# A change to a kernel

A Trainium2 kernel in raw Bass. Each change is traced through the code before it is run; then its result is given, and at the end why.

## The inputs

From the reference program:

~~~python
kernel_name = 'mk_hybrid_d2_jaxref_r8_c81c25'
~~~

The reference program's inputs, by name, type and shape:

~~~text
L0_attn_a_h: float32 [4, 512, 128]
L0_attn_a_w_qc: float32 [128, 32]
L0_attn_a_w_qup: float32 [32, 512]
L0_attn_a_w_k: float32 [128, 64]
L0_attn_a_w_v: float32 [128, 64]
L0_attn_a_g_qnorm: float32 [64]
L0_attn_a_g_knorm: float32 [64]
L0_attn_a_w_gate: float32 [64, 3]
L0_attn_a_b_gate: float32 [3]
L0_attn_a_sink_logit: float32 [8]
L0_attn_a_w_out_group: float32 [2, 256, 64]
L0_attn_a_w_out: float32 [128, 128]
L0_attn_b_attn_mask: bool [128, 128]
L0_attn_b_Wq: float32 [128, 128]
L0_attn_b_bq: float32 [128]
L0_attn_b_Wk: float32 [128, 128]
L0_attn_b_bk: float32 [128]
L0_attn_b_Wv: float32 [128, 128]
L0_attn_b_bv: float32 [128]
L0_attn_b_Wo: float32 [128, 128]
L0_attn_b_bo: float32 [128]
L0_attn_b_ln1_g: float32 [128]
L0_attn_b_ln1_b: float32 [128]
L0_attn_b_W1: float32 [128, 512]
L0_attn_b_b1: float32 [512]
L0_attn_b_W2: float32 [512, 128]
L0_attn_b_b2: float32 [128]
L0_attn_b_ln2_g: float32 [128]
L0_attn_b_ln2_b: float32 [128]
L0_ffn_gate_w: float32 [8, 128]
L0_ffn_wi_gate: float32 [8, 512, 128]
L0_ffn_wi_up: float32 [8, 512, 128]
L0_ffn_wo: float32 [8, 128, 512]
L1_attn_a_Wk: float32 [128, 128]
L1_attn_a_Wv: float32 [128, 128]
L1_attn_a_Wr: float32 [128, 128]
L1_attn_a_Wo: float32 [128, 128]
L1_attn_a_spatial_decay: float32 [128]
L1_attn_a_spatial_first: float32 [128]
L1_attn_a_mix_k: float32 [128]
L1_attn_a_mix_v: float32 [128]
L1_attn_a_mix_r: float32 [128]
L1_attn_b_w_qkv: float32 [384, 128]
L1_attn_b_b_qkv: float32 [384]
L1_ffn_attention_mask: float32 [4, 1, 512, 512]
L1_ffn_position_ids: int32 [4, 512]
L1_ffn_router_w: float32 [128, 1]
L1_ffn_router_b: float32 [1]
L1_ffn_wq: float32 [128, 128]
L1_ffn_wk: float32 [128, 128]
L1_ffn_wv: float32 [128, 128]
L1_ffn_wo: float32 [128, 128]
L1_ffn_w1: float32 [128, 512]
L1_ffn_w2: float32 [512, 128]
L1_ffn_ln1: float32 [128]
L1_ffn_ln2: float32 [128]
~~~

## The kernel

This version passes the check below. Parts that the changes do not touch are left out, as marked.

~~~python
from contextlib import ExitStack
import numpy as np
import concourse.bass as bass
from concourse import mybir
ALU = mybir.AluOpType
ACT = mybir.ActivationFunctionType
AX = mybir.AxisListType.X
F32 = mybir.dt.float32
I32 = mybir.dt.int32
B, T, C = 4, 512, 128
P = 128
NC = T // P
A_H, A_D, A_CR = 8, 64, 32
A_NB = T // A_CR
A_WINDOW, A_QC, A_ROPE = 64, 32, 32
H, DH = 16, 8
F, E = 512, 8
# ... lines 18 to 20 left out
GROUP = 16
CHUNKS = B * T // P
TOP = 2
HOLD = TOP * CAPACITY
PIECES = HOLD // P
NEG = -1e30
PI_BELOW = 3.1415925
def split_two_pi():
    rest, parts = 2 * np.pi, []
    for bits in (2.0 ** -8, 2.0 ** -19):
        parts.append(float(np.floor(rest / bits) * bits))
        rest -= parts[-1]
    return parts + [float(np.float32(rest))]
TWO_PI = split_two_pi()
def constants():
    p = np.arange(P)
# ... lines 37 to 42 stand in the diff
    k["same8"] = f(p[:, None] // DH == p[None, :] // DH)
    k["feature"] = f(p[:, None] % DH == np.arange(DH)[None, :])
    k["upto"] = f(p[:, None] <= p[None, :])
    half = A_ROPE // 2
    inv = (np.float32(1.0) / np.float32(10000.0) ** (np.arange(half, dtype=np.float32) * np.float32(2.0) / np.float32(A_ROPE))).astype(np.float32)
    ang = np.arange(T, dtype=np.float32)[:, None] * inv[None, :]
    cos, sin = np.cos(ang), np.sin(ang)
    c64, s64 = np.ones((A_D, T), np.float32), np.zeros((A_D, T), np.float32)
    c64[:half], c64[half:2 * half] = cos.T, cos.T
    s64[:half], s64[half:2 * half] = -sin.T, sin.T
    k["rope_cos"], k["rope_sin"] = f(np.tile(c64, (2, 1))), f(np.tile(s64, (2, 1)))
    causal = np.zeros((P, T))
    causal[:, T - P:] = np.where(p[:, None] >= p[None, :], 0.0, NEG)
    k["causal"] = f(causal)
    d = (p[:, None] + P) - np.arange(2 * P)[None, :]
# ... lines 58 to 87 left out
    k["minus_half"] = f(np.full((P, NC), -0.5))
# ... lines 89 to 95 left out
def parameters(a):
# ... lines 97 to 120 left out
    wide = np.zeros((4, P, P), wog.dtype)
# ... lines 122 to 153 left out
class Steps:
    def __init__(self, sem, order, turns):
        self.sem, self.order, self.turns, self.seen = sem, order, turns, []
    def mark(self, name):
        if self.seen and name == self.seen[0]:
            self.seen = []
        assert name not in self.seen, name
        self.seen.append(name)
        return self.sem, self.unit
# ... lines 163 to 168 left out
    def end(self, turns=None):
        n = 1 if self.order is None else len(self.order)
        return self.sem, (self.turns if turns is None else turns) * (n * self.unit) + self.entered
# ... lines 172 to 175 left out
class Stage:
    def __init__(self, name, sem, plan, turns=B, lanes=()):
        self.name = name
        self.counters = {}
        for lane in lanes:
            order = None if plan is None else plan[name][lane]
            self.counters[lane] = LaneSteps(sem(f"{name}_{lane}"), order, turns)
            self.lanes = self.counters
        for engine in ("pe", "act", "dve", "pool", "dma"):
            kind = DmaSteps if engine == "dma" else Steps
            order = None if plan is None else plan[name][engine]
            if order is None or order:
                self.counters[engine] = kind(sem(f"{name}_{engine}"), order, turns)
# ... lines 189 to 191 left out
    def finished(self, e, turns=None):
        for c in self.counters.values():
            if c.order is None or c.order:
                e.wait_ge(*c.end(turns))
class Layer:
    turns = B
# ... lines 198 to 205 left out
class Norm(Layer):
    turns = 1
# ... lines 208 to 211 left out
        self.square = [M.sq, M.sd]
        self.cols = M.norm_cols
    def pe(self, e, M, L, b):
        for i in range(B + 2):
            if i < B:
                if i >= 2:
                    e.wait_ge(*L.dve(f"centred{i - 2}", 0))
                e.matmul(M.ps[i % 2][:, :], M.k("mean"), self.source(M)[:, i, :], start=True, stop=True).then_inc(*L.pe.mark(f"mean{i}"))
            if 1 <= i <= B:
                j = i - 1
                e.wait_ge(*L.act(f"square{j}", 0))
                if j >= 2:
                    e.wait_ge(*L.dve(f"var{j - 2}", 0))
                for c in range(NC):
                    mm = e.matmul(M.ps[2 + j % 2][:, c:c + 1], self.square[j % 2][:, c * P:(c + 1) * P], M.k("mean")[:, 0:1], start=True, stop=True)
                mm.then_inc(*L.pe.mark(f"var{j}"))
            if i >= 2:
                j = i - 2
                e.wait_ge(*L.pool(f"inv{j}", 0))
                if j >= 2:
                    e.wait_ge(*L.dve(f"norm{j - 2}", 0))
                for c in range(NC):
                    mm = e.transpose(M.ps[4 + j % 2][:, c * P:(c + 1) * P], self.inv(j)[:, c:c + 1].broadcast_to([P, P]), M.k("ident"))
                mm.then_inc(*L.pe.mark(f"inv{j}"))
    def var(self, i):
        return self.cols[:, NC * i:NC * (i + 1)]
    def inv(self, i):
        return self.cols[:, NC * (B + i):NC * (B + i + 1)]
    def act(self, e, M, L, b):
        for i in range(B):
            e.wait_ge(*L.dve(f"centred{i}", 0))
            if i >= 2:
                e.wait_ge(*L.pe(f"var{i - 2}", 0))
            e.activation(self.square[i % 2][:, :], M.hs[:, i, :], ACT.Square).then_inc(*L.act.mark(f"square{i}"))
    def pool(self, e, M, L, b):
        for i in range(B):
            e.wait_ge(*L.dve(f"var{i}", 0))
            e.tensor_tensor(self.inv(i), self.var(i), M.k("minus_half")[:, 0:NC], ALU.pow).then_inc(*L.pool.mark(f"inv{i}"))
    def dve(self, e, M, L, b):
        for i in range(B + 2):
            if i < B:
                e.wait_ge(*L.pe(f"mean{i}", 0))
                e.tensor_tensor(M.hs[:, i, :], self.source(M)[:, i, :], M.ps[i % 2][:, :], ALU.subtract).then_inc(*L.dve.mark(f"centred{i}"))
            if 1 <= i <= B:
                j = i - 1
                e.wait_ge(*L.pe(f"var{j}", 0))
                e.tensor_scalar(self.var(j), M.ps[2 + j % 2][:, 0:NC], 1e-5, None, ALU.add).then_inc(*L.dve.mark(f"var{j}"))
            if i >= 2:
                j = i - 2
                e.wait_ge(*L.pe(f"inv{j}", 0))
                if self.gain is None:
                    e.tensor_tensor(M.hs[:, j, :], M.hs[:, j, :], M.ps[4 + j % 2][:, :], ALU.mult).then_inc(*L.dve.mark(f"norm{j}"))
                else:
                    e.scalar_tensor_tensor(M.hs[:, j, :], M.hs[:, j, :], M.w(self.gain), M.ps[4 + j % 2][:, :], ALU.mult, ALU.mult)\
                        .then_inc(*L.dve.mark(f"norm{j}"))
                    e.wait_ge(*L.dve(f"norm{j}", 0))
                    self.shifted(e, M, j).then_inc(*L.dve.mark(f"shifted{j}"))
class Route(Layer):
    turns = 1
# ... lines 271 to 273 left out
    def pe(self, e, M, L, b):
        for i in range(CHUNKS):
            h = M.hs[:, i // NC, i % NC * P:(i % NC + 1) * P]
            mm = e.matmul(M.ps[0][:, i * E:(i + 1) * E], h, M.w("e_gate"), start=True, stop=True)
        mm.then_inc(*L.pe.mark("logits"))
        for i in range(CHUNKS):
            h = M.hs[:, i // NC, i % NC * P:(i % NC + 1) * P]
            mm = e.transpose(M.ps[4 + i // NC][:, i % NC * P:(i % NC + 1) * P], h, M.k("ident"))
            if i % NC == NC - 1:
                mm.then_inc(*L.pe.mark(f"turned{i // NC}"))
    def act(self, e, M, L, b):
        for i in range(B):
            e.wait_ge(*L.pe(f"turned{i}", 0))
            e.activation(self.h_tok[:, i, :], M.ps[4 + i][:, :], ACT.Copy).then_inc(*L.act.mark(f"h_tok{i}"))
    def dve(self, e, M, L, b):
        e.wait_ge(*L.pe("logits", 0))
        e.tensor_copy(self.lg, M.ps[0][:, 0:CHUNKS * E]).then_inc(*L.dve.mark("lg"))
class Experts(Layer):
    needs_experts = True
    turns = 1
    lanes = ("scatter", "load0", "load1", "store0", "store1") + tuple(f"fetch{b}" for b in range(B))
    def __init__(self, M):
# ... lines 296 to 299 left out
        at = [0]
# ... lines 301 to 335 left out
    def pool(self, e, M, L, b):
        e.wait_ge(M.slots_cleared, 16)
        e.wait_ge(*L.dve("scatter_i", 0))
        for i in range(TOP * CHUNKS):
            e.indirect_dma_start(M.D["slots"], bass.IndirectOffsetOnAxis(self.scatter_i[:, i:i + 1], 0), self.h_tok[:, i % CHUNKS, :], None)\
                .then_inc(*L.counters["scatter"].mark(f"scatter{i}"))
        e.wait_ge(*L.dve("gather_i", 0))
        e.wait_ge(*L.counters["store0"].end())
        e.wait_ge(*L.counters["store1"].end())
        for c in range(CHUNKS):
            for k in range(TOP):
                i = k * CHUNKS + c
                e.indirect_dma_start(self.fetched[:, k, c, :], None, M.D["slots_out"], bass.IndirectOffsetOnAxis(self.gather_i[:, i:i + 1], 0))\
                    .then_inc(*L.counters[f"fetch{c // NC}"].mark(f"fetch{i}"))
# ... lines 350 to 419 left out
    def dve(self, e, M, L, b):
        wide = lambda a: a.unsqueeze(2).broadcast_to([P, CHUNKS, E])
        rank = M.k("expert_rank").unsqueeze(1).broadcast_to([P, CHUNKS, E])
        def step(name, ins, wait=True):
            ins.then_inc(*L.dve.mark(name))
            if wait:
                e.wait_ge(*L.dve(name, 0))
# ... lines 427 to 486 left out
        def residual(bb):
            e.wait_ge(*L.pe(f"back{bb}", 0))
            e.tensor_tensor(M.x[:, bb, :], M.x[:, bb, :], M.ps[bb][:, :], ALU.add).then_inc(*L.dve.mark(f"residual{bb}"))
        for bb in range(B):
# ... lines 491 to 494 left out
            for c in range(bb * NC, (bb + 1) * NC):
                e.wait_ge(*L.dve(f"first_result{c}", 0))
                ins = e.scalar_tensor_tensor(self.combined[:, c, :], self.fetched[:, 1, c, :], self.weight[:, 1, c:c + 1],
                                             self.combined[:, c, :], ALU.mult, ALU.add)
            ins.then_inc(*L.dve.mark(f"combined{bb}"))
# ... lines 500 to 502 left out
class Flow(Layer):
# ... lines 504 to 512 left out
        self.cols = M.small[:, 0:128]
# ... lines 514 to 516 left out
    def before(self, e, M, which, sem):
        if which == "dve":
            e.tensor_tensor_scan(M.sq[:, :], M.k("ones"), M.k("ones"), 0.0, ALU.mult, ALU.add).then_inc(sem, 1)
            e.wait_ge(sem, 1)
            e.reciprocal(self.inv_count, M.sq[:, :]).then_inc(sem, 1)
# ... lines 522 to 525 left out
    def pe(self, e, M, L, b):
        L.finished(e, b)
        e.wait_ge(*L.dve("norm", b))
        for n, w in enumerate(("f_Wq", "f_Wk", "f_Wv")):
            e.matmul(M.ps[2 + n][:, :], M.w(w), M.h[:, :], start=True, stop=True).then_inc(*L.pe.mark(f"proj{n}"))
        def head_sums(tag, base):
            for n, src in enumerate((self.da, self.db)):
                e.wait_ge(*L.dve(f"{tag}{n}", b))
                for c in range(NC):
                    at = base + 64 * n + H * c
# ... lines 536 to 558 left out
        def add(d):
            e.wait_ge(*L.dve(f"answer{d}", b))
            e.matmul(M.ps[4][:, :], M.k("ident"), self.answer[d % 3], start=(d == 0), stop=(d == DH - 1)).then_inc(*L.pe.mark(f"added{d}"))
# ... lines 562 to 576 left out
    def act(self, e, M, L, b):
        L.finished(e, b)
        for n, (dst, bias, fn) in enumerate(((self.q, "f_bq", ACT.Sigmoid), (self.k, "f_bk", ACT.Sigmoid), (self.v, "f_bv", ACT.Identity))):
            e.wait_ge(*L.pe(f"proj{n}", b))
            e.activation(dst[:, :], M.ps[2 + n][:, :], fn, bias=M.w(bias)).then_inc(*L.act.mark(("q", "k", "v")[n]))
        e.wait_ge(*L.dve("src", b))
        e.activation(self.rows[1].rearrange("p (h d) -> p h d", d=DH), self.sink_cols.unsqueeze(2).broadcast_to([P, NC * H, DH]), ACT.Sigmoid)\
            .then_inc(*L.act.mark("sink"))
        e.activation(self.src_cols, self.src_cols, ACT.Exp).then_inc(*L.act.mark("src"))
        e.wait_ge(*L.pe("sink_back", b))
        e.activation(self.sink, M.ps[6][:, :], ACT.Copy).then_inc(*L.act.mark("sink_row"))
    def dve(self, e, M, L, b):
        L.finished(e, b)
        e.tensor_copy(M.h[:, :], M.hs[:, b, :]).then_inc(*L.dve.mark("norm"))
        q, k, v, qe, ke, ca, cb, da, db = (x[:, :] for x in (self.q, self.k, self.v, self.qe, self.ke, self.ca, self.cb, self.da, self.db))
        eps, ones = self.eps, M.k("ones")
        def step(name, ins, wait=True):
            ins.then_inc(*L.dve.mark(name))
            if wait:
                e.wait_ge(*L.dve(name, b))
# ... lines 597 to 639 left out
        def run(d):
            e.wait_ge(*L.dve(f"product{d}", b))
            step(f"running{d}", e.tensor_tensor_scan(self.running[d % 3], ones, self.product[d % 3], 0.0, ALU.mult, ALU.add), False)
# ... lines 643 to 660 left out
        e.scalar_tensor_tensor(M.hs[:, b, :], M.ps[2][:, :], M.w("f_bo"), M.h[:, :], ALU.add, ALU.add).then_inc(*L.dve.mark("with_in"))
class FlowNorm(Norm):
    gain, shift = "f_ln1_g", "f_ln1_b"
    def source(self, M):
        return M.hs
    def shifted(self, e, M, i):
        return e.tensor_scalar(M.hs[:, i, :], M.hs[:, i, :], M.w(self.shift), None, ALU.add)
class FlowFeed(Layer):
    turns = 1
    def __init__(self, M):
        self.mid = [M.wide[:, NF * i:NF * (i + 1), :] for i in range(2)]
    def pe(self, e, M, L, b):
        def down(i):
            if i >= 2:
                e.wait_ge(*L.dve(f"with_ffn{i - 2}", 0))
            for f in range(NF):
                e.wait_ge(*L.act(f"gelu{i}_{f}", 0))
                mm = e.matmul(M.ps[4 + i % 2][:, :], M.w("f_W2")[:, f * P:(f + 1) * P], self.mid[i % 2][:, f, :], start=(f == 0), stop=(f == NF - 1))
            mm.then_inc(*L.pe.mark(f"down{i}"))
        for i in range(B):
            for f in range(NF):
                if i >= 1:
                    e.wait_ge(*L.act(f"gelu{i - 1}_{f}", 0))
                e.matmul(M.ps[f][:, :], M.w("f_W1")[:, f * P:(f + 1) * P], M.hs[:, i, :], start=True, stop=True).then_inc(*L.pe.mark(f"up{i}_{f}"))
            if i >= 1:
                down(i - 1)
        down(B - 1)
    def act(self, e, M, L, b):
        for i in range(B):
            if i >= 2:
                e.wait_ge(*L.pe(f"down{i - 2}", 0))
            for f in range(NF):
                e.wait_ge(*L.pe(f"up{i}_{f}", 0))
                e.activation(self.mid[i % 2][:, f, :], M.ps[f][:, :], ACT.Gelu, bias=M.w("f_b1")[:, f:f + 1]).then_inc(*L.act.mark(f"gelu{i}_{f}"))
    def dve(self, e, M, L, b):
        for i in range(B):
            e.wait_ge(*L.pe(f"down{i}", 0))
            e.scalar_tensor_tensor(M.hs[:, i, :], M.ps[4 + i % 2][:, :], M.w("f_b2"), M.hs[:, i, :], ALU.add, ALU.add)\
                .then_inc(*L.dve.mark(f"with_ffn{i}"))
class FlowOut(FlowNorm):
    gain, shift = "f_ln2_g", "f_ln2_b"
# ... lines 702 to 773 stand in the diff
        self.h_tok = t(0)
        self.onehot = t(1)[:, 0:NC * SLOTS].rearrange("p (c s) -> p c s", s=SLOTS)
        self.row, self.rest = t(4), t(5)
        self.unread = [t(2), t(3), M.sq[:, :], M.sd[:, :], M.xc[:, :], M.h2[:, :]] + [M.wide[:, 5 + i, :] for i in range(6)]
        self.masks = M.wide[:, 0:4, :]
        self.seen = M.wide[:, 4, 0:NC * SLOTS].rearrange("p (c s) -> p c s", s=SLOTS)
        self.weight, self.rank, self.tie, self.reach, self.kept = (s[:, 4 * i:4 * i + 4] for i in range(5))
        self.posf = s[:, 32:36]
        n = B * SLOTS
        self.xs_all, self.ws_all, self.angle_all, self.mask_all = t(6)[:, 0:n], t(6)[:, n:2 * n], t(7)[:, 0:n], t(7)[0:SLOTS, n:2 * n]
        self.slot_rows = M.wide[0:SLOTS, 16:20, :]
    def slots(self, a, b):
        return a.rearrange("p (b s) -> p b s", b=B)[:, b, :]
    def pe(self, e, M, L, b):
        S = SLOTS
        L.finished(e, b)
        e.wait_ge(*L.dve("norm", b))
        ident = M.k("ident")
# ... lines 792 to 794 left out
        for c in range(NC):
            mm = e.transpose(M.ps[3][:, c * P:(c + 1) * P], M.h[:, c * P:(c + 1) * P], ident)
        mm.then_inc(*L.pe.mark("h_tok"))
        e.wait_ge(*L.dve("weight", b))
        for c in range(NC):
            mm = e.transpose(M.ps[4][:, c * P:(c + 1) * P], self.weight[:, c:c + 1].broadcast_to([P, P]), ident)
# ... lines 801 to 804 left out
        for i, lhs in enumerate((lambda c: self.h_tok[:, c * P:(c + 1) * P], lambda c: self.posf[:, c:c + 1].broadcast_to([P, P]),
                                 lambda c: self.weight[:, c:c + 1].broadcast_to([P, P]))):
# ... lines 807 to 810 left out
        for c in range(NC):
            e.transpose(M.ps[7][:, c * P:(c + 1) * P], self.kept[:, c:c + 1].broadcast_to([P, P]), ident)
        for c in range(NC):
            mm = e.transpose(M.ps[6][0:S, c * P:(c + 1) * P], self.onehot[:, c, :], ident)
# ... lines 815 to 825 left out
    def act(self, e, M, L, b):
        S = SLOTS
        L.finished(e, b)
        e.dma_start(self.masks, M.D["mask"][:, bass.ts(b, 1), :, :].rearrange("p b c t -> p (b c) t")).then_inc(*L.dma.mark("mask"))
        e.wait_ge(*L.pe("h_tok", b))
        e.activation(self.h_tok, M.ps[3][:, :], ACT.Copy).then_inc(*L.act.mark("h_tok"))
        e.wait_ge(*L.pe("weight_row", b))
        e.activation(self.row, M.ps[4][:, :], ACT.Copy).then_inc(*L.act.mark("weight_row"))
        e.wait_ge(*L.pe("slot_rows", b))
        e.activation(self.slot_rows[:, b, :], M.ps[6][0:S, :], ACT.Copy).then_inc(*L.act.mark("slot_rows"))
        e.wait_ge(*L.pe("mask_rows", b))
        e.activation(self.seen.rearrange("p c s -> p (c s)"), M.ps[2][:, 0:NC * S], ACT.Copy).then_inc(*L.act.mark("mask_rows"))
    def dve(self, e, M, L, b):
        S = SLOTS
        L.finished(e, b)
        def step(name, ins, wait=True):
            ins.then_inc(*L.dve.mark(name))
            if wait:
                e.wait_ge(*L.dve(name, b))
        e.tensor_copy(M.h[:, :], M.hs[:, b, :]).then_inc(*L.dve.mark("norm"))
# ... lines 846 to 868 left out
        step("keep", e.tensor_tensor(self.rest, M.h[:, :], M.ps[7][:, :], ALU.mult))
# ... lines 870 to 872 left out
class DepthBlock(DepthPick):
    turns = 1
# ... lines 875 to 891 left out
        self.rsd, self.o = t(5)[:, 0:n], t(5)[:, n:2 * n]
# ... lines 893 to 895 left out
        self.mx, self.den = M.small[:, 64:96].rearrange("p (r h) -> p r h", h=H), M.small[:, 96:128].rearrange("p (r h) -> p r h", h=H)
        self.angles = M.h2[:, 0:n], M.h2[:, n:2 * n]
    def pe(self, e, M, L, b):
        S, N = SLOTS, self.N
        ident = M.k("ident")
        e.wait_ge(*L.act("sq1", 0))
        e.matmul(M.ps[4][:, 0:N], M.k("mean"), self.sq, start=True, stop=True).then_inc(*L.pe.mark("ms1"))
# ... lines 903 to 926 left out
        for r in range(self.PAIRS):
            for w in range(2):
                bb = 2 * r + w
                e.wait_ge(*L.act(f"prob_t{r}_1", 0))
# ... lines 931 to 938 left out
        e.matmul(M.ps[5][:, 0:N], M.k("mean"), self.sq, start=True, stop=True).then_inc(*L.pe.mark("ms2"))
# ... lines 940 to 957 left out
    def pool(self, e, M, L, b):
        e.wait_ge(*L.act("v", 0))
        for bb in range(B):
            of_pair = M.k("head_of_pair").rearrange("p (m h) -> p m h", h=H)
            e.tensor_tensor(self.v_pair[:, bb, :, :].rearrange("p m (h d) -> p m h d", d=DH), of_pair.unsqueeze(3).broadcast_to([P, H // 2, H, DH]),
                            self.v[:, bb * C:(bb + 1) * C].rearrange("p (h d) -> p h d", d=DH).unsqueeze(1).broadcast_to([P, H // 2, H, DH]), ALU.mult).then_inc(*L.pool.mark(f"v_pair{bb}"))
    def act(self, e, M, L, b):
        S, N = SLOTS, self.N
        e.activation(self.sq, self.xs_all, ACT.Square).then_inc(*L.act.mark("sq1"))
        e.wait_ge(*L.pe("ms1", 0))
        e.activation(self.sd, M.ps[4][:, 0:N], ACT.Sqrt, bias=M.k("eps6")).then_inc(*L.act.mark("sd1"))
        for bb in range(B):
            e.activation(self.mask2[bb % 2 * S:(bb % 2 + 1) * S, bb // 2, :], self.slots(self.mask_all, bb), ACT.Copy).then_inc(*L.act.mark(f"mask{bb}"))
# ... lines 971 to 974 left out
        e.activation(self.v[:, :], M.ps[6][:, :], ACT.Copy).then_inc(*L.act.mark("v"))
        for r in range(self.PAIRS):
            e.wait_ge(*L.dve(f"centred{r}", 0))
            p = self.prob[:, r, :, :].rearrange("p h s -> p (h s)")
            e.activation(p, p, ACT.Exp).then_inc(*L.act.mark(f"exp{r}"))
# ... lines 980 to 985 left out
        e.activation(self.o, M.ps[7][:, 0:N], ACT.Copy).then_inc(*L.act.mark("o"))
        e.wait_ge(*L.dve("x1", 0))
        e.activation(self.sq, self.x1, ACT.Square).then_inc(*L.act.mark("sq2"))
        e.wait_ge(*L.pe("ms2", 0))
        e.activation(self.sd, M.ps[5][:, 0:N], ACT.Sqrt, bias=M.k("eps6")).then_inc(*L.act.mark("sd2"))
# ... lines 991 to 994 left out
        e.activation(self.proc.rearrange("p b f -> p (b f)"), M.ps[6][0:S, :], ACT.Copy).then_inc(*L.act.mark("proc_tok"))
    def dve(self, e, M, L, b):
        S, N = SLOTS, self.N
        def step(name, ins, wait=True):
            ins.then_inc(*L.dve.mark(name))
            if wait:
                e.wait_ge(*L.dve(name, 0))
        cases = ((self.angles[0], self.a, 0.25), (self.angles[1], self.b2, 0.0))
        def both(name, make):
# ... lines 1004 to 1006 left out
        both("turns", lambda dst, tmp, quarter: e.tensor_scalar(tmp, self.angle_all, 1.0 / (2 * np.pi), quarter, ALU.mult, ALU.add))
# ... lines 1008 to 1024 left out
        for i, (x, y, dst) in enumerate(((self.a, self.b2, self.q), (self.c, self.d, self.kk))):
# ... lines 1026 to 1032 left out
        wide = lambda a: a.unsqueeze(2).broadcast_to([P, H, S])
        for r in range(self.PAIRS):
            banks = (0, 1) if r == 0 else (4, 5)
            e.wait_ge(*L.pe(f"scores{r}_1", 0))
# ... lines 1037 to 1057 left out
class TokenAttention(Layer):
# ... lines 1059 to 1063 left out
    def __init__(self, M):
# ... lines 1065 to 1068 left out
        tiles = [t(11), w[:, 16, :], w[:, 17, :], M.xc[:, :], M.h2[:, :], M.sd[:, :], M.sq[:, :], M.h[:, :]]
# ... lines 1070 to 1093 left out
    def pe(self, e, M, L, b):
# ... lines 1095 to 1127 left out
        for c in range(NC):
            for m in range(A_H // 2):
                at = (c % 2 * 4 + m) * 64
# ... lines 1131 to 1182 left out
    def square(self, M, u):
        return (M.sq, M.sd)[u % 2][:, :]
# ... lines 1185 to 1202 left out
    def act(self, e, M, L, b):
# ... lines 1204 to 1208 left out
        for dst, lo in ((self.v_even, 0), (self.v_odd, A_D)):
# ... lines 1210 to 1219 left out
        for n, (lo, hi) in enumerate(((0, 1), (1, 5))):
            e.activation(self.rms_wide[:, lo * T:hi * T].rearrange("p (s d) -> p s d", d=A_D),
                         self.rms[:, lo * 8:hi * 8].unsqueeze(2).broadcast_to([P, 8 * (hi - lo), A_D]), ACT.Copy).then_inc(*L.act.mark(f"rms_wide{n}"))
        e.wait_ge(*L.dve("gate_in", b))
        e.activation(self.g, self.g, ACT.Exp, scale=-1.0).then_inc(*L.act.mark("gate_exp"))
        e.wait_ge(*L.dve("comp_c", b))
        e.activation(self.comp, self.comp, ACT.Exp, scale=self.SCALE).then_inc(*L.act.mark("comp_exp"))
        n = len(self.STEPS)
        for s in range(n + self.TURN):
            if s == self.TURN:
                e.wait_ge(*L.pe("comp_t", b))
                e.activation(self.comp_t, M.ps[7][:, :], ACT.Copy).then_inc(*L.act.mark("comp_t"))
            for o in range(2):
                if s < n:
                    c, m = self.STEPS[s]
                    st, W, bw = self.stat[s % self.RING], (c + 1) * P, min(c + 1, 2) * P
                    e.wait_ge(*L.dve(f"bias{s}", b))
# ... lines 1237 to 1241 left out
                if s >= self.TURN:
# ... lines 1243 to 1247 left out
                    e.activation(self.prob_t[c % 2][:, 0:c + 1, o, m, :], M.ps[self.TURNED[(2 * r + o) % 3]][:, 0:(c + 1) * P].rearrange("p (j q) -> p j q", q=P),
                                 ACT.Copy).then_inc(*L.act.mark(f"turned{r}{'eo'[o]}"))
# ... lines 1250 to 1253 left out
        e.activation(M.sq[:, :], M.ps[0][:, :], ACT.Copy).then_inc(*L.act.mark("grouped"))
    def act_mix(self, e, M, L, b, c):
        e.wait_ge(*L.pe(f"values{c}", b))
        e.activation(self.mix[:, :, c * P:(c + 1) * P], M.ps[6][:, :].rearrange("p (m q) -> p m q", q=P), ACT.Copy).then_inc(*L.act.mark(f"mix{c}"))
    def dve(self, e, M, L, b):
        L.finished(e, b)
        def step(name, ins, wait=True):
            ins.then_inc(*L.dve.mark(name))
            if wait:
                e.wait_ge(*L.dve(name, b))
        e.tensor_copy(M.h[:, :], M.hs[:, b, :]).then_inc(*L.dve.mark("norm"))
        step("sink", e.tensor_scalar(self.sink, M.w("a_sink"), 1.0 / self.SCALE, None, ALU.mult), False)
        halves = [(slice(64 * o, 64 * o + 64), 32 * o) for o in range(2)]
        for rows, at in halves:
# ... lines 1268 to 1276 left out
        for u in range(5):
            dst, g = (self.k, "a_gk") if u == 0 else (self.q[u - 1], "a_gq")
# ... lines 1279 to 1288 left out
        seen = M.k("blocks_seen").rearrange("p (c n) -> p c n", n=A_NB)
# ... lines 1290 to 1297 left out
        wide = lambda a, n: a.unsqueeze(2).broadcast_to([P, NC * A_H, n])
# ... lines 1299 to 1366 left out
        step("residual", e.tensor_tensor(M.x[:, b, :], M.x[:, b, :], M.ps[1][:, :], ALU.add), False)
class BlockProject(Layer):
    turns = 1
    def __init__(self, M):
        self.rows = M.wide[:, 0:12, :].rearrange("p a t -> p (a t)").rearrange("p (c n) -> p c n", c=CHUNKS)
    def pe(self, e, M, L, b):
        for i in range(CHUNKS):
            if i >= 8:
                e.wait_ge(*L.dve(f"rows{i - 8}", 0))
            e.matmul(M.ps[i % 8][:, 0:3 * C], M.hs[:, i // NC, i % NC * P:(i % NC + 1) * P], M.w("b_w"), start=True, stop=True).then_inc(*L.pe.mark(f"qkv{i}"))
    def dve(self, e, M, L, b):
        for i in range(CHUNKS):
            e.wait_ge(*L.pe(f"qkv{i}", 0))
            e.tensor_tensor(self.rows[:, i, :], M.ps[i % 8][:, 0:3 * C], M.w("b_b"), ALU.add).then_inc(*L.dve.mark(f"rows{i}"))
# ... lines 1381 to 1384 left out
class BlockAttend(Layer):
    prepares = True
    turns = 1
# ... lines 1388 to 1393 left out
        self.mx, self.den = (M.small[:, 256 * i:256 * (i + 1)].rearrange("p (q h) -> p q h", h=H) for i in range(2))
# ... lines 1395 to 1409 left out
    def pool(self, e, M, L, b):
        for kind in ("score", "value"):
            if kind == "value":
                e.wait_ge(*L.dve("prob", b))
            for i in range(GROUP):
                if self.on_pool(i):
                    if i >= 4:
                        e.wait_ge(*L.dve(f"{kind}_sum{i - 4}", b))
                    self.product(e, kind, i).then_inc(*L.pool.mark(f"{kind}{i}"))
    def dve(self, e, M, L, b):
        def step(name, ins):
            ins.then_inc(*L.dve.mark(name))
            e.wait_ge(*L.dve(name, b))
        def products(kind):
            for i in range(GROUP):
# ... lines 1425 to 1428 left out
                if kind == "score":
                    ins = e.tensor_reduce(self.s[:, i, :, :], self.prod[i % 4].rearrange("p (k h d) -> p k h d", h=H, d=DH), AX, ALU.add)
                else:
                    ins = e.tensor_reduce(self.out[:, :, i, :], self.prod[i % 4].rearrange("p (k h d) -> p h d k", h=H, d=DH), AX, ALU.add)
                ins.then_inc(*L.dve.mark(f"{kind}_sum{i}"))
# ... lines 1434 to 1436 left out
        wide = lambda a: a.unsqueeze(2).broadcast_to([P, GROUP, GROUP, H])
        step("max", e.tensor_reduce(self.mx, over_k, AX, ALU.max))
        step("centred", e.tensor_tensor(self.s, self.s, wide(self.mx), ALU.subtract))
        e.wait_ge(*L.act("exp", b))
        step("sum", e.tensor_reduce(self.den, over_k, AX, ALU.add))
        step("inv", e.reciprocal(self.den, self.den))
        step("prob", e.tensor_tensor(self.s, self.s, wide(self.den), ALU.mult))
        products("value")
    def act(self, e, M, L, b):
        e.wait_ge(*L.dve("centred", b))
        flat = self.s.rearrange("p q k h -> p (q k h)")
        e.activation(flat, flat, ACT.Exp, scale=float(1.0 / np.sqrt(DH))).then_inc(*L.act.mark("exp"))
# ... lines 1449 to 1454 left out
class BlockMerge(Layer):
    turns = 1
    lanes = tuple(f"load{b}" for b in range(B))
    def __init__(self, M):
        self.rows = M.tiles[:, 0:B, :]
# ... lines 1460 to 1463 left out
    def pe(self, e, M, L, b):
        for i in range(B):
            e.wait_ge(*L.counters[f"load{i}"].end())
            for c in range(NC):
                mm = e.transpose(M.ps[i][:, c * P:(c + 1) * P], self.rows[:, i, c * P:(c + 1) * P], M.k("ident"))
            mm.then_inc(*L.pe.mark(f"turned{i}"))
    def dve(self, e, M, L, b):
        for i in range(B):
            e.wait_ge(*L.pe(f"turned{i}", 0))
            e.tensor_tensor(M.x[:, i, :], M.x[:, i, :], M.ps[i][:, :], ALU.add).then_inc(*L.dve.mark(f"residual{i}"))
class Memory:
    def __init__(self, nc, ctx, const_cols, param_cols):
        def sb(name, shape, dt=F32):
            return ctx.enter_context(nc.sbuf_tensor(name, shape, dt))
        self.const_cols, self.param_cols = const_cols, param_cols
        self.consts = sb("consts", [P, max(b for a, b in const_cols.values())])
        self.params = sb("params", [P, max(b for a, b in param_cols.values())])
        self.x = sb("x", [P, B, T])
        self.h = sb("h", [P, T])
        self.hs = sb("hs", [P, B, T])
        self.norm_cols = sb("norm_cols", [P, 2 * NC * B])
        self.h2 = sb("h2", [P, T])
        self.xc, self.sq, self.sd = (sb(n, [P, T]) for n in ("xc", "sq", "sd"))
        self.tiles = sb("tiles", [P, 12, T])
        self.wide = sb("wide", [P, 20, T])
        self.big = sb("big", [P, 9 * T])
        self.small = sb("small", [P, 640])
        self.expert_gate = sb("expert_gate", [P, E, F])
        self.expert_up = sb("expert_up", [P, E, F])
        self.expert_out = sb("expert_out", [P, E, NF, C])
        self.pos = sb("pos", [P, B * NC], I32)
        self.slot_index = sb("slot_index", [P, 2 * TOP * CHUNKS], I32)
        self.ps = [ctx.enter_context(nc.psum_tensor(f"bank{i}", [P, T], F32)) for i in range(8)]
    def k(self, name):
        a, b = self.const_cols[name]
        return self.consts[:, a:b]
    def w(self, name, rows=P):
        a, b = self.param_cols[name]
# ... lines 1502 to 1508 stand in the diff
    with ExitStack() as ctx:
        shared = []
        def sem(name):
            if plan is None and shared:
                return shared[0]
            shared.append(ctx.enter_context(nc.semaphore(name)))
            return shared[-1]
        M = Memory(nc, ctx, const_cols, param_cols)
        M.D = D
        loaded, experts_loaded, stored = sem("loaded"), sem("experts_loaded"), sem("stored")
        M.slots_cleared = sem("slots_cleared")
        layers, prepared = [], {}
        for n in LAYERS:
            for i, cls in enumerate(KINDS[n]):
                name = f"l{n}_{i}"
                layers.append((cls(M), Stage(name, sem, plan, cls.turns, cls.lanes)))
                prepared[name] = sem(f"{name}_prepared") if cls.prepares else None
        block = ctx.enter_context(nc.Block())
        def run(e, which):
            before = None
            for layer, L in layers:
                work = layer.parts()[which]
                if before is not None:
                    before.finished(e)
# ... lines 1533 to 1536 left out
                if work is not None:
                    if layer.needs_experts and which == "pe":
                        e.wait_ge(experts_loaded, 3 * 16)
                    if layer.turns == 1:
                        work(e, M, L, 0)
                    else:
                        with e.Fori(0, layer.turns) as b:
# ... lines 1544 to 1563 left out
        def _(sp):
# ... lines 1565 to 1570 left out
            sp.dma_start(D["slots"][0:E * HOLD, :].rearrange("(p n r) c -> p n (r c)", p=P, r=2), zeros.unsqueeze(1).broadcast_to([P, HOLD * E // P // 2, 2 * C])).then_inc(M.slots_cleared, 16)
# ... lines 1572 to 1574 left out
            last = run(sp, "sp")
# ... lines 1576 to 1580 left out
def kernel(**inputs):
# ... lines 1582 to 1584 left out
    def pack(named):
        cols, at = {}, 0
# ... lines 1587 to 1589 left out
        return np.ascontiguousarray(np.concatenate(list(named.values()), axis=1)), cols
# ... lines 1591 to 1617 left out
~~~

## The check

Each version is built for the chip and then run in the instruction-level simulator with its race detector on. The run must end, and the outputs must be finite and agree with the reference within bounds. A version can fail by a data race, a semaphore race, a deadlock, NaN or inf, wrong values, a read of memory that it has not written, or a refusal by the build. The simulator fills memory that was never written with NaN and refuses most reads of bytes that still belong to an earlier tile.

## Change 1, to the kernel above

~~~diff
--- before.py
+++ after.py
@@ -37,6 +37,8 @@
     f = lambda a: np.asarray(a, np.float32).reshape(P, -1)
     k = {}
     k["mean"] = f(np.full((P, P), 1.0 / C))
+    k["centre"] = f(np.eye(P) - 1.0 / C)
+    k["unshifted"] = f(p[:, None] >= C // 2)
     k["ident"] = f(np.eye(P))
     k["ones"] = f(np.ones((P, T)))
     k["head2"] = f(np.where(p[:, None] // 64 == np.arange(2)[None, :], 1.0 / 64, 0.0))
@@ -702,72 +704,170 @@
     def shifted(self, e, M, i):
         return e.scalar_tensor_tensor(M.x[:, i, :], M.hs[:, i, :], M.w(self.shift), M.x[:, i, :], ALU.add, ALU.add)
 class TimeMix(Layer):
+    turns = 1
+    Q = C // 4
+    NAMES = ("k", "r", "v")
     def __init__(self, M):
-        self.xx, self.xk, self.xv, self.xr, self.ek, self.eku, self.sr, self.v = (M.tile(i) for i in range(8))
-        self.sa, self.sb, self.t, self.den, self.num = (M.wide[:, i, :] for i in range(5))
-        self.one_less, self.cols = M.small[:, 0:3], M.small[:, 4:8]
-        self.decay = M.tile(8)
+        t, w = M.tile, M.wide
+        self.near = [t(0), t(1)]
+        self.ek, self.er = [t(2), t(3)], [t(4), t(5)]
+        both = M.tiles[:, 6:8, :].rearrange("p a t -> p (a t)")
+        self.here = {n: both[:, i * C:(i + 1) * C] for i, n in enumerate(self.NAMES)}
+        self.there = {n: both[0:2 * self.Q, (3 + i) * C:(4 + i) * C] for i, n in enumerate(self.NAMES)}
+        self.decay = t(8)
+        self.square = [t(9), t(10)]
+        self.ekv, self.den, self.inv = w[:, 0, :], w[:, 5, :], w[:, 6, :]
+        self.sa, self.sb = (w[:, i:i + 2, :].rearrange("p a t -> p (a t)")[:, 0:T + 1] for i in (1, 3))
+        self.num = [w[:, 7, :], w[:, 8, :]]
+        s = M.small
+        self.less, self.keep, self.cols = s[:, 0:3], s[:, 4:7], s[:, 8:10]
+        self.var, self.rsd = ([s[:, at + NC * i:at + NC * (i + 1)] for i in range(B)] for at in (16, 32))
     def pe(self, e, M, L, b):
-        L.finished(e, b)
-        for n, (w, s) in enumerate((("r_Wk", self.xk), ("r_Wv", self.xv), ("r_Wr", self.xr))):
-            e.wait_ge(*L.dve(f"mixed{n}", b))
-            e.matmul(M.ps[2 + n][:, :], M.w(w), s[:, :], start=True, stop=True).then_inc(*L.pe.mark(f"proj{n}"))
-        e.wait_ge(*L.dve("gated", b))
-        e.matmul(M.ps[5][:, :], M.w("r_Wo"), self.num, start=True, stop=True).then_inc(*L.pe.mark("out"))
+        def centre(i):
+            if i >= 2:
+                e.wait_ge(*L.dve(f"h{i - 2}", 0))
+            e.matmul(M.ps[i % 2][:, :], M.k("centre"), M.x[:, i, :], start=True, stop=True).then_inc(*L.pe.mark(f"centre{i}"))
+        def scale(i):
+            e.wait_ge(*L.act(f"square{i}", 0))
+            if i >= 1:
+                e.wait_ge(*L.dve(f"var{i - 1}", 0))
+            for c in range(NC):
+                mm = e.matmul(M.ps[3][:, c:c + 1], self.square[i % 2][:, c * P:(c + 1) * P], M.k("mean")[:, 0:1], start=True, stop=True)
+            mm.then_inc(*L.pe.mark(f"var{i}"))
+            e.wait_ge(*L.pool(f"rsd{i}", 0))
+            if i >= 1:
+                e.wait_ge(*L.dve(f"h{i - 1}", 0))
+            for c in range(NC):
+                mm = e.transpose(M.ps[2][:, c * P:(c + 1) * P], self.rsd[i][:, c:c + 1].broadcast_to([P, P]), M.k("ident"))
+            mm.then_inc(*L.pe.mark(f"scale{i}"))
+        def project(i):
+            e.wait_ge(*L.dve(f"h{i}", 0))
+            for n, bank in zip(self.NAMES, (4, 6, 5)):
+                if i == 0:
+                    e.wait_ge(*L.pool(f"here_{n}", 0))
+                else:
+                    e.wait_ge(*(L.dve(f"ekv{i - 1}", 0) if n == "v" else L.act(f"e{n}{i - 1}", 0)))
+                e.matmul(M.ps[bank][:, :], self.here[n], M.hs[:, i, :], start=True, stop=False)
+                if n == "k":
+                    e.wait_ge(*L.act(f"near{i}_1", 0))
+                if i == 0:
+                    e.wait_ge(*L.pool(f"there_{n}", 0))
+                e.matmul(M.ps[bank][:, :], self.there[n], self.near[i % 2][0:2 * self.Q, :], start=False, stop=True).then_inc(*L.pe.mark(f"{n}{i}"))
+        def out(i):
+            e.wait_ge(*L.dve(f"gated{i}", 0))
+            if i >= 1:
+                e.wait_ge(*L.dve(f"residual{i - 1}", 0))
+            e.matmul(M.ps[7][:, :], M.w("r_Wo"), self.num[i % 2], start=True, stop=True).then_inc(*L.pe.mark(f"out{i}"))
+        centre(0)
+        centre(1)
+        scale(0)
+        scale(1)
+        project(0)
+        for i in range(B):
+            if i + 2 < B:
+                centre(i + 2)
+            if i + 1 < B:
+                project(i + 1)
+            if i + 2 < B:
+                scale(i + 2)
+            out(i)
     def act(self, e, M, L, b):
-        L.finished(e, b)
-        e.activation(self.cols[:, 0:1], M.w("r_spatial_decay"), ACT.Exp, scale=1.0 / T).then_inc(*L.act.mark("decay_col"))
-        e.activation(self.cols[:, 1:2], M.w("r_spatial_first"), ACT.Copy, scale=1.0 / T).then_inc(*L.act.mark("first_col"))
-        e.wait_ge(*L.act("first_col", b))
-        e.wait_ge(*L.pe("proj0", b))
-        e.activation(self.ek[:, :], M.ps[2][:, :], ACT.Exp).then_inc(*L.act.mark("ek"))
-        e.activation(self.eku[:, :], M.ps[2][:, :], ACT.Exp, bias=self.cols[:, 1:2]).then_inc(*L.act.mark("eku"))
-        e.wait_ge(*L.pe("proj2", b))
-        e.activation(self.sr[:, :], M.ps[4][:, :], ACT.Sigmoid).then_inc(*L.act.mark("sr"))
+        def square(i):
+            e.wait_ge(*L.pe(f"centre{i}", 0))
+            if i >= 2:
+                e.wait_ge(*L.pe(f"var{i - 2}", 0))
+            e.activation(self.square[i % 2], M.ps[i % 2][:, :], ACT.Square).then_inc(*L.act.mark(f"square{i}"))
+        def exps(i):
+            for n, dst, sign in (("k", self.ek, 1.0), ("r", self.er, -1.0)):
+                e.wait_ge(*L.pe(f"{n}{i}", 0))
+                if i >= 2:
+                    e.wait_ge(*L.dve(f"both{i - 2}", 0))
+                bank = 4 if n == "k" else 6
+                e.activation(dst[i % 2], M.ps[bank][:, :], ACT.Exp, scale=sign).then_inc(*L.act.mark(f"e{n}{i}"))
+        def near(i):
+            Q = self.Q
+            e.wait_ge(*L.dve(f"h{i}", 0))
+            if i >= 2:
+                e.wait_ge(*L.pe(f"v{i - 2}", 0))
+            else:
+                e.wait_ge(*L.dve("zero1", 0))
+            e.activation(self.near[i % 2][0:Q, 1:T], M.hs[0:Q, i, 0:T - 1], ACT.Copy).then_inc(*L.act.mark(f"near{i}_0"))
+            e.activation(self.near[i % 2][Q:2 * Q, 0:T - 1], M.hs[Q:2 * Q, i, 1:T], ACT.Copy).then_inc(*L.act.mark(f"near{i}_1"))
+        e.activation(self.cols[:, 0:1], M.w("r_spatial_decay"), ACT.Exp, scale=1.0 / T).then_inc(*L.act.mark("decay"))
+        e.activation(self.cols[:, 1:2], M.w("r_spatial_first"), ACT.Exp, scale=1.0 / T).then_inc(*L.act.mark("first"))
+        square(0)
+        square(1)
+        near(0)
+        near(1)
+        for i in range(B):
+            exps(i)
+            if i >= 1 and i + 1 < B:
+                near(i + 1)
+            if i + 2 < B:
+                square(i + 2)
+    def pool(self, e, M, L, b):
+        Q = self.Q
+        def rsd(i):
+            e.wait_ge(*L.dve(f"var{i}", 0))
+            e.tensor_tensor(self.rsd[i], self.var[i], M.k("minus_half")[:, 0:NC], ALU.pow).then_inc(*L.pool.mark(f"rsd{i}"))
+        for i, n in enumerate(self.NAMES):
+            e.wait_ge(*L.dve(f"keep{i}", 0))
+            e.tensor_scalar(self.here[n], M.w(f"r_W{n}"), self.keep[:, i:i + 1], None, ALU.mult).then_inc(*L.pool.mark(f"here_{n}"))
+            e.tensor_scalar(self.there[n], M.w(f"r_W{n}")[0:2 * Q, :], self.less[0:2 * Q, i:i + 1], None, ALU.mult).then_inc(*L.pool.mark(f"there_{n}"))
+        for i in range(B):
+            rsd(i)
     def dve(self, e, M, L, b):
-        L.finished(e, b)
-        e.tensor_copy(M.h[:, :], M.hs[:, b, :]).then_inc(*L.dve.mark("norm"))
-        Q = C // 4
-        e.wait_ge(*L.dve("norm", b))
-        e.tensor_copy(self.xx[0:Q, 1:T], M.h[0:Q, 0:T - 1]).then_inc(*L.dve.mark("shift_a"))
-        e.memset(self.xx[0:Q, 0:1], 0.0).then_inc(*L.dve.mark("shift_b"))
-        e.tensor_copy(self.xx[Q:2 * Q, 0:T - 1], M.h[Q:2 * Q, 1:T]).then_inc(*L.dve.mark("shift_c"))
-        e.memset(self.xx[Q:2 * Q, T - 1:T], 0.0).then_inc(*L.dve.mark("shift_d"))
-        e.tensor_copy(self.xx[2 * Q:C, :], M.h[2 * Q:C, :]).then_inc(*L.dve.mark("shift_e"))
-        mixes = [M.w(n) for n in ("r_mix_k", "r_mix_v", "r_mix_r")]
-        for n, m in enumerate(mixes):
-            e.tensor_scalar(self.one_less[:, n:n + 1], m, -1.0, 1.0, ALU.mult, ALU.add).then_inc(*L.dve.mark(f"less{n}"))
-        e.wait_ge(*L.dve("less2", b))
-        for n, (m, s) in enumerate(zip(mixes, (self.xk, self.xv, self.xr))):
-            e.tensor_scalar(self.t, self.xx[:, :], self.one_less[:, n:n + 1], None, ALU.mult).then_inc(*L.dve.mark(f"other{n}"))
-            e.wait_ge(*L.dve(f"other{n}", b))
-            e.scalar_tensor_tensor(s[:, :], M.h[:, :], m, self.t, ALU.mult, ALU.add).then_inc(*L.dve.mark(f"mixed{n}"))
-            e.wait_ge(*L.dve(f"mixed{n}", b))
-        e.wait_ge(*L.act("decay_col", b))
-        e.tensor_scalar(self.decay[:, :], M.k("ones"), self.cols[:, 0:1], None, ALU.mult).then_inc(*L.dve.mark("decay"))
-        e.wait_ge(*L.dve("decay", b))
-        e.wait_ge(*L.act("ek", b))
-        e.wait_ge(*L.pe("proj1", b))
-        e.tensor_tensor(self.t, self.ek[:, :], M.ps[3][:, :], ALU.mult).then_inc(*L.dve.mark("ekv"))
-        e.wait_ge(*L.dve("ekv", b))
-        e.tensor_tensor_scan(self.sa, self.decay[:, :], self.t, 0.0, ALU.mult, ALU.add).then_inc(*L.dve.mark("scan_a"))
-        e.tensor_tensor_scan(self.sb, self.decay[:, :], self.ek[:, :], 0.0, ALU.mult, ALU.add).then_inc(*L.dve.mark("scan_b"))
-        e.wait_ge(*L.act("eku", b))
-        e.wait_ge(*L.dve("scan_b", b))
-        e.tensor_tensor(self.num, self.eku[:, :], M.ps[3][:, :], ALU.mult).then_inc(*L.dve.mark("num0"))
-        e.tensor_copy(self.den, self.eku[:, :]).then_inc(*L.dve.mark("den0"))
-        e.wait_ge(*L.dve("den0", b))
-        e.tensor_tensor(self.num[:, 1:T], self.num[:, 1:T], self.sa[:, 0:T - 1], ALU.add).then_inc(*L.dve.mark("num"))
-        e.tensor_tensor(self.den[:, 1:T], self.den[:, 1:T], self.sb[:, 0:T - 1], ALU.add).then_inc(*L.dve.mark("den"))
-        e.wait_ge(*L.dve("den", b))
-        e.reciprocal(self.t, self.den).then_inc(*L.dve.mark("inv"))
-        e.wait_ge(*L.dve("inv", b))
-        e.tensor_tensor(self.num, self.num, self.t, ALU.mult).then_inc(*L.dve.mark("wkv"))
-        e.wait_ge(*L.dve("wkv", b))
-        e.wait_ge(*L.act("sr", b))
-        e.tensor_tensor(self.num, self.num, self.sr[:, :], ALU.mult).then_inc(*L.dve.mark("gated"))
-        e.wait_ge(*L.pe("out", b))
-        e.tensor_tensor(M.x[:, b, :], M.x[:, b, :], M.ps[5][:, :], ALU.add).then_inc(*L.dve.mark("residual"))
+        def step(name, ins, wait=True):
+            ins.then_inc(*L.dve.mark(name))
+            if wait:
+                e.wait_ge(*L.dve(name, 0))
+        def var(i):
+            e.wait_ge(*L.pe(f"var{i}", 0))
+            step(f"var{i}", e.tensor_scalar(self.var[i], M.ps[3][:, 0:NC], 1e-5, None, ALU.add), False)
+        def normed(i):
+            e.wait_ge(*L.pe(f"scale{i}", 0))
+            step(f"centred{i}", e.tensor_copy(M.hs[:, i, :], M.ps[i % 2][:, :]))
+            step(f"h{i}", e.tensor_tensor(M.hs[:, i, :], M.hs[:, i, :], M.ps[2][:, :], ALU.mult), False)
+        def mixed(i):
+            ek, er, num = self.ek[i % 2], self.er[i % 2], self.num[i % 2]
+            e.wait_ge(*L.act(f"ek{i}", 0))
+            e.wait_ge(*L.pe(f"v{i}", 0))
+            step(f"scan_b{i}", e.tensor_tensor_scan(self.sb[:, 1:T + 1], self.decay, ek, 0.0, ALU.mult, ALU.add), False)
+            step(f"ekv{i}", e.tensor_tensor(self.ekv, ek, M.ps[5][:, :], ALU.mult))
+            step(f"scan_a{i}", e.tensor_tensor_scan(self.sa[:, 1:T + 1], self.decay, self.ekv, 0.0, ALU.mult, ALU.add), False)
+            e.wait_ge(*L.dve(f"scan_b{i}", 0))
+            step(f"den{i}", e.scalar_tensor_tensor(self.den, ek, self.cols[:, 1:2], self.sb[:, 0:T], ALU.mult, ALU.add))
+            e.wait_ge(*L.act(f"er{i}", 0))
+            step(f"both{i}", e.scalar_tensor_tensor(self.den, er, 1.0, self.den, ALU.add, ALU.mult))
+            step(f"inv{i}", e.reciprocal(self.inv, self.den), False)
+            if i >= 2:
+                e.wait_ge(*L.pe(f"out{i - 2}", 0))
+            step(f"num{i}", e.scalar_tensor_tensor(num, self.ekv, self.cols[:, 1:2], self.sa[:, 0:T], ALU.mult, ALU.add))
+            step(f"gated{i}", e.tensor_tensor(num, num, self.inv, ALU.mult), False)
+        def residual(i):
+            e.wait_ge(*L.pe(f"out{i}", 0))
+            step(f"residual{i}", e.tensor_tensor(M.x[:, i, :], M.x[:, i, :], M.ps[7][:, :], ALU.add), False)
+        mixes = [M.w(f"r_mix_{n}") for n in self.NAMES]
+        for i, m in enumerate(mixes):
+            step(f"less{i}", e.tensor_scalar(self.less[:, i:i + 1], m, -1.0, 1.0, ALU.mult, ALU.add))
+            step(f"keep{i}", e.scalar_tensor_tensor(self.keep[:, i:i + 1], self.less[:, i:i + 1], M.k("unshifted"), m, ALU.mult, ALU.add), False)
+        for i, s in enumerate((self.sa, self.sb)):
+            step(f"scan_zero{i}", e.memset(s[:, 0:1], 0.0), False)
+        for i, a in enumerate(self.near):
+            step(f"edge{i}", e.memset(a[0:self.Q, 0:1], 0.0), False)
+            step(f"zero{i}", e.memset(a[self.Q:2 * self.Q, T - 1:T], 0.0), False)
+        e.wait_ge(*L.act("first", 0))
+        step("decay", e.tensor_scalar(self.decay, M.k("ones"), self.cols[:, 0:1], None, ALU.mult), False)
+        var(0)
+        var(1)
+        normed(0)
+        normed(1)
+        for i in range(B):
+            mixed(i)
+            if i + 2 < B:
+                var(i + 2)
+                normed(i + 2)
+            residual(i)
 class DepthPick(Layer):
     def __init__(self, M):
         t, s = M.tile, M.small
@@ -1502,7 +1602,7 @@
         return self.params[0:rows, a:b]
     def tile(self, i):
         return self.tiles[:, i, :]
-KINDS = {1: [Norm, TokenAttention], 2: [Norm, Route, Experts], 3: [Norm, Flow, FlowNorm, FlowFeed, FlowOut], 4: [Norm, Route, Experts], 5: [Norm, TimeMix], 6: [Norm, DepthPick, DepthBlock],
+KINDS = {1: [Norm, TokenAttention], 2: [Norm, Route, Experts], 3: [Norm, Flow, FlowNorm, FlowFeed, FlowOut], 4: [Norm, Route, Experts], 5: [TimeMix], 6: [Norm, DepthPick, DepthBlock],
          7: [Norm, BlockProject, BlockAttend, BlockMerge], 8: [Norm, DepthPick, DepthBlock]}
 LAYERS = [1, 2, 3, 4, 5, 6, 7, 8]
 def program(nc, D, const_cols, param_cols, plan=None):
~~~

### Trace

1. Hunks in order.
 - `constants`: adds `k["centre"]` = I - 1/C, [128,128], and `k["unshifted"]`, [128,1].
 - `TimeMix`: becomes `turns = 1`, runs four batches in one pipeline, does its own norm, and gains a `pool` part. It touches tiles 0..10, `wide` 0..8, `M.small` columns 0..47, `M.hs`, `M.x`, all eight banks, and the stage's pe, act, dve and pool counters.
 - `KINDS[5]`: drops `Norm`.

2. Norm arithmetic. The old `Norm` on this path gave x minus its channel mean, times (var+1e-5)^-0.5. Now `centre` @ x gives x - mean in ps[0/1] (the matrix is symmetric). `Square` goes to tiles 9/10, four one-column matmuls fill ps[3][:,0:4], DVE adds 1e-5, Pool raises to `minus_half`, and the transposes spread it into ps[2]. The class attributes of the old `Norm` are left out, but `if self.gain is None` takes the plain multiply, and old `TimeMix` read `M.hs` directly. `FlowNorm` alone is printed with a gain and a shift. Nothing printed asks for a gain here.

3. Mix arithmetic. Old input: h*m + xx*(1-m), where xx is shifted in rows 0..31 and 32..63 and equals h above. `keep` = less*unshifted + m: for p<64 it is m, for p>=64 it is 1. `here` = W rows times `keep`; `there` = W[0:64] times `less`; `near` holds the two shifts. The sum matches. Names k, r, v go to banks 4, 6, 5, and `mixes` follows the same NAMES order, so index i pairs the right mix with the right W.

4. WKV arithmetic. `first` = exp(first/T), so ek*first = old eku. `sa[:,0]`=0 and the scan writes 1..512, so `sa[:,0:T]` is the exclusive sum. den = (ek*first+sb)*(1+er) with er=exp(-r), which folds in the sigmoid. The result is num/den. It matches.

5. Layout. `both` has 1024 columns; the last `there` ends at 768. `sa` uses wide 1..2 columns 0..512, `sb` wide 3..4, ekv 0, den 5, inv 6, num 7/8: disjoint. Small: less 0:3, keep 4:7, cols 8:10, var 16:32, rsd 32:48: disjoint.

6. Does any engine cycle exist? PE order: centre0, centre1, scale0, scale1, project0; then (centre2, project1, scale2, out0), (centre3, project2, scale3, out1), (project3, out2), out3. DVE: setup, var0, var1, normed0, normed1; then mixed0, var2, normed2, residual0; mixed1, var3, normed3, residual1; mixed2, residual2; mixed3, residual3. ACT: square0, square1, near0, near1; exps0, square2; exps1, near2, square3; exps2, near3; exps3.
 - scale1 needs dve var0 and h0; DVE reaches h0 after var1 and scale0, and var1's matmuls precede the h0 wait. Good.
 - project0 needs h0, near0_1 and the Pool weights; Pool needs only keep0..2.
 - project1: k1 needs ek0, which comes after near1, which needs h1, which needs scale1, already issued. v1 needs ekv0, which needs ek0 and v0.
 - scale2: square2 follows exps0 (k0, r0 done); var2 on DVE follows mixed0, which needs er0 only. normed2 needs scale2; out0 comes after it on PE and residual0 after it on DVE. Good.
 - Middle, i=1: k2 needs near2_1, which needs h2 and v0. v2 needs ekv1, reached after residual0, whose out0 is already issued. scale3 needs square3, after near2.
 - Last: k3 needs near3_1 (h3, v1, exps2). exps2 needs both0. v3 needs ekv2 after residual1, after out1. out3 needs gated3, and residual2 needs out2. No cycle.

7. Banks 0/1: can DVE's `centred{i}` copy meet ACT's square on one bank? The copy waits `scale{i}`; PE issued that after pool `rsd{i}`, after dve `var{i}`, after pe `var{i}`, after `square{i}`. That chain orders them. PE's centre2 waits h0, and h0 waits centred0; square0 is behind too. Closed.

8. Other banks. ps[3]: var matmul i+1 waits dve var{i}. ps[2]: scale{i} waits h{i-1}. ps[4]/ps[6]: next k/r waits ek/er. ps[5]: v{i+1} waits `ekv{i}`, its only reader. ps[7]: out{i} waits residual{i-1}. Each pair of accumulating matmuls is adjacent in its bank, the first `start=True`, and no other group opens there between them. The Trainium skill's PSUM page says a clear covers the bank and written quadrants; the ps[3] columns are single matmuls, so clearing bits loses no data. The K=64 operands both start at partition 0.

9. `near` edges: who writes column 0 of rows 0..31 and column 511 of rows 32..63? DVE `edge` and `zero` memsets. ACT waits `zero1` before near0/near1 and PE waits `near{i}_1`, so PE is behind the memsets. near2 waits pe `v0`, the last reader of `near[0]` in k, r, v order, and writes only the interior, so the zeros remain.

10. DVE against itself. The skill's vector page warns that a same-engine read after write needs a semaphore.
 - `keep{i}` follows a wait on `less{i}`.
 - `h{i}` follows a wait on `centred{i}`.
 - `decay`, `scan_zero`: later own waits (centred0) cover them, since the counter is ordered.
 - Trip 0 of mixed: scan_b; ekv, waited; scan_a unwaited; den, waited, whose value passes scan_a. So `num` reads `sa` safely. both is waited and inv is unwaited, then `num` is waited, which passes inv; gated reads both safely.
 - scan_b1 overwrites `sb` after den0 was waited. ekv1 overwrites `ekv` after num0 was waited. inv1 overwrites `inv` after waits past gated0. Closed.

11. Double buffers. ek/er[i%2] are rewritten after `both{i-2}`; readers scan_b, ekv, den and both are all at or before it. num[i%2] waits out{i-2}. square[i%2] waits pe var{i-2}. `M.x[:,i]` is rewritten by residual{i} after out{i}, which PE completes after centre{i}. `here`/`there`: PE's waits at i=0 hold for later trips, and the weights are never rewritten.

12. Legality. Pool ops read and write SBUF only; `pow` has the form `Norm` uses. ACT copies keep input and output on the same partitions, starting at 0 or 32. Two-SBUF-input DVE ops all start at partition 0. `er, 1.0, den` has an immediate scalar; `unshifted` is [P,1].

13. Neighbouring layers. `before.finished(e)` waits on every counter of the former stage on each engine, so dropping `Norm` moves that barrier from `Norm` to `TimeMix`. All reads of `M.x` by PE follow it. Mark names are unique per engine (`v0` and `var0` differ, `zero0` and `scan_zero0` differ), so the assertion in `mark` holds. `Steps.end` with turns 1 counts one pass. Layer 6 `Norm` refills `hs`. The body of `parts()` is left out, but other layers define `pool` the same way.

14. Weighing: no fault appeared in arithmetic, order, space or legality. The riskiest new access is `centred{i}`, a DVE read of a bank that ACT also reads; `e.wait_ge(*L.pe(f"scale{i}", 0))` closes it through the rsd chain. Next is the unwaited `scan_a`, closed by the wait on `den{i}`. The forecast is that the version passes.

Verdict before the run: it passes the check (chance of passing: 90 in 100).

### Result

The version passed the check.

## Why change 1 passed

A near version failed with a data race:

~~~text
RaceCondition: Serialization hazard (Pool instruction with Q7 core 0 writing SBUF partitions 32-47 then Pool instruction with Q7 core 2 writing SBUF partitions 32-47): the earlier instruction is Pool instruction #164 and engine Pool is only synchronized with Pool instructions through #96 when the current instruction issues; two Q7 cores both reading, or both writing, the same 16 SBUF partitions at the same time can corrupt data and hang the Pool engine (seen on trn2 hardware). Make the Pool engine wait for the earlier instruction's completion before it issues the current one.
Earlier instruction:
[cut]
~~~

From that version to this one:

~~~diff
--- before.py
+++ after.py
@@ -750,5 +750,5 @@
                 e.matmul(M.ps[bank][:, :], self.here[n], M.hs[:, i, :], start=True, stop=False)
                 if n == "k":
-                    e.wait_ge(*L.pool(f"near{i}_1", 0))
+                    e.wait_ge(*L.act(f"near{i}_1", 0))
                 if i == 0:
                     e.wait_ge(*L.pool(f"there_{n}", 0))
@@ -785,10 +785,23 @@
                 bank = 4 if n == "k" else 6
                 e.activation(dst[i % 2], M.ps[bank][:, :], ACT.Exp, scale=sign).then_inc(*L.act.mark(f"e{n}{i}"))
+        def near(i):
+            Q = self.Q
+            e.wait_ge(*L.dve(f"h{i}", 0))
+            if i >= 2:
+                e.wait_ge(*L.pe(f"v{i - 2}", 0))
+            else:
+                e.wait_ge(*L.dve("zero1", 0))
+            e.activation(self.near[i % 2][0:Q, 1:T], M.hs[0:Q, i, 0:T - 1], ACT.Copy).then_inc(*L.act.mark(f"near{i}_0"))
+            e.activation(self.near[i % 2][Q:2 * Q, 0:T - 1], M.hs[Q:2 * Q, i, 1:T], ACT.Copy).then_inc(*L.act.mark(f"near{i}_1"))
         e.activation(self.cols[:, 0:1], M.w("r_spatial_decay"), ACT.Exp, scale=1.0 / T).then_inc(*L.act.mark("decay"))
         e.activation(self.cols[:, 1:2], M.w("r_spatial_first"), ACT.Exp, scale=1.0 / T).then_inc(*L.act.mark("first"))
         square(0)
         square(1)
+        near(0)
+        near(1)
         for i in range(B):
             exps(i)
+            if i >= 1 and i + 1 < B:
+                near(i + 1)
             if i + 2 < B:
                 square(i + 2)
@@ -798,24 +811,10 @@
             e.wait_ge(*L.dve(f"var{i}", 0))
             e.tensor_tensor(self.rsd[i], self.var[i], M.k("minus_half")[:, 0:NC], ALU.pow).then_inc(*L.pool.mark(f"rsd{i}"))
-        def near(i):
-            e.wait_ge(*L.dve(f"h{i}", 0))
-            if i >= 2:
-                e.wait_ge(*L.pe(f"v{i - 2}", 0))
-            e.tensor_copy(self.near[i % 2][0:Q, 1:T], M.hs[0:Q, i, 0:T - 1]).then_inc(*L.pool.mark(f"near{i}_0"))
-            e.tensor_copy(self.near[i % 2][Q:2 * Q, 0:T - 1], M.hs[Q:2 * Q, i, 1:T]).then_inc(*L.pool.mark(f"near{i}_1"))
-        for i in range(2):
-            e.memset(self.near[i][0:Q, 0:1], 0.0).then_inc(*L.pool.mark(f"first{i}"))
-            e.memset(self.near[i][Q:2 * Q, T - 1:T], 0.0).then_inc(*L.pool.mark(f"last{i}"))
         for i, n in enumerate(self.NAMES):
             e.wait_ge(*L.dve(f"keep{i}", 0))
             e.tensor_scalar(self.here[n], M.w(f"r_W{n}"), self.keep[:, i:i + 1], None, ALU.mult).then_inc(*L.pool.mark(f"here_{n}"))
             e.tensor_scalar(self.there[n], M.w(f"r_W{n}")[0:2 * Q, :], self.less[0:2 * Q, i:i + 1], None, ALU.mult).then_inc(*L.pool.mark(f"there_{n}"))
-        rsd(0)
-        rsd(1)
-        near(0)
-        near(1)
-        for i in range(2, B):
+        for i in range(B):
             rsd(i)
-            near(i)
     def dve(self, e, M, L, b):
         def step(name, ins, wait=True):
@@ -854,5 +853,8 @@
             step(f"keep{i}", e.scalar_tensor_tensor(self.keep[:, i:i + 1], self.less[:, i:i + 1], M.k("unshifted"), m, ALU.mult, ALU.add), False)
         for i, s in enumerate((self.sa, self.sb)):
-            step(f"zero{i}", e.memset(s[:, 0:1], 0.0), False)
+            step(f"scan_zero{i}", e.memset(s[:, 0:1], 0.0), False)
+        for i, a in enumerate(self.near):
+            step(f"edge{i}", e.memset(a[0:self.Q, 0:1], 0.0), False)
+            step(f"zero{i}", e.memset(a[self.Q:2 * self.Q, T - 1:T], 0.0), False)
         e.wait_ge(*L.act("first", 0))
         step("decay", e.tensor_scalar(self.decay, M.k("ones"), self.cols[:, 0:1], None, ALU.mult), False)
~~~

Every Pool instruction in the passing `TimeMix.pool` starts at partition 0: `self.here[n]`, the `[0:2 * Q, :]` slices of `there`, and `self.rsd[i]`. Pool cores are counted from an operand's start partition, so consecutive instructions always give partitions 32-47 to core 2.

The near version broke this. It put memsets and copies into `self.near[...][Q:2 * Q, ...]` on Pool, with Q = 32, where core 0 serves 32-47. The message reports core 0, then core 2, writing 32-47, with Pool synchronised only through #96 while the earlier instruction is #164.

The pair is likely the second `last{i}` memset followed by `here_k`. The wait between them, `L.dve(f"keep{i}", 0)`, says nothing about Pool's own completion. The later `near1_1` then `rsd2` pair was ordered, since `var2` comes after PE's wait on `near1_1`.

The passing version gives the copies to ACT and the edge memsets to DVE. `e.wait_ge(*L.dve("zero1", 0))` orders the memsets before the first copies, and PE's `L.act(f"near{i}_1", 0)` orders the copies before the matmul.

The deciding rule, no two Q7 cores both reading, or both writing, the same 16 partitions without a completion wait, comes from the message. The Trainium skill's GPSIMD page adds that consecutive Pool instructions are no barrier between cores. The harm on a chip is not run here; the message cites trn2 hardware.

The trace in hindsight. The forecast was right. Steps 6 to 11 decided it: the engine walk, the bank handoffs, the `near` edges and the double buffers all hold when recounted. Two details are false, and neither changes the forecast. Step 2 says that `FlowNorm` alone is printed with a gain and a shift, but `FlowOut` is printed with its own, `"f_ln2_g", "f_ln2_b"`. Step 6 says that `mixed0` needs er0 only, but it also waits for `ek0` and `v0`, both of which can complete before that point.

One risk was left unexamined: step 12 checks only Pool's memory and the `pow` form, not which core serves which partitions from one Pool instruction to the next. Start partition 0 in all Pool operands closes it.

Step 2 rests on the left-out gain of `Norm`, and step 13 on the left-out body of `parts()`; the pass settles both for the simulator.

To carry over. When work on a partition slice moves onto or off Pool, list the start partition of each Pool operand in order, and where two instructions, neighbouring or not, start differently and overlap in partitions, look for a wait on Pool's own completion between them.
